# A change to a kernel

A Trainium2 kernel in raw Bass. Each change is traced through the code before it is run; then its result is given, and at the end why.

## The inputs

The reference program's inputs, by name, type and shape:

~~~text
x: float32 [32, 128, 128]
ctx_1024: float32 [32, 128, 128]
L0_attn_Wq: float32 [128, 1024]
L0_attn_Wk: float32 [128, 1024]
L0_attn_Wv: float32 [128, 1024]
L0_attn_Wo: float32 [1024, 128]
L0_attn_betas: float32 [1, 16, 1, 64]
L0_xattn_Wq: float32 [128, 128]
L0_xattn_Wk: float32 [128, 128]
L0_xattn_Wv: float32 [128, 128]
L0_ffn_Wg: float32 [128, 8]
L0_ffn_bg: float32 [8]
L0_ffn_W1: float32 [8, 128, 512]
L0_ffn_b1: float32 [8, 512]
L0_ffn_W2: float32 [8, 512, 128]
L0_ffn_b2: float32 [8, 128]
~~~

## The kernel

This version passes the check below. Parts that the changes do not touch are left out, as marked.

~~~python
from contextlib import ExitStack
import numpy as np
import concourse.bass as bass
from concourse import mybir
F32 = mybir.dt.float32
F32R = mybir.dt.float32r
U32 = mybir.dt.uint32
ALU = mybir.AluOpType
ACT = mybir.ActivationFunctionType
X = mybir.AxisListType.X
P = 128
B = 32
D = 128
H = 16
SEG = 2
L = 64
DK = 64
C = 16
J = L // H
HF = C * DK
BANK = 512
EPS = 1e-5
SM_SCALE = 1.0 / np.sqrt(DK)
E = 8
HID = 512
FT = HID // P
G = 4
# ... lines 28 to 33 stand in the diff
    head, seg = (tok % L) // J, tok // L
    z_sum = np.concatenate([(head[:, None] == np.arange(odd, L // J, 2)[None, :]) & (seg[:, None] <= 1 - n)
                            for odd in range(2) for n in range(2)], axis=1).astype(np.float32)
    half = D // 2
    scale_vec = (np.arange(0, D, 2, dtype=np.float32) + np.float32(0.4 * D)) / np.float32(1.4 * D)
    pos = np.arange(P, dtype=np.float32)
    scale = scale_vec[None, :] ** (pos / np.float32(512.0))[:, None]
    freqs = np.float32(1.0) / np.float32(10000.0) ** (np.arange(half, dtype=np.float32) / np.float32(half))
    ang = pos[:, None] * freqs[None, :]
    sin, cos = np.sin(ang), np.cos(ang)
    tabs = []
    for s in (scale, np.float32(1.0) / scale):
        for t in (cos, sin):
            tabs.append(np.repeat(t * s, 2, axis=-1).T)
    diff = pos[None, :] - pos[:, None]
    decay = np.where(diff >= 0, np.float32(0.96875) ** np.maximum(diff, 0), 0.0)
    def row(values):
        return np.tile(np.asarray(values, np.float32).reshape(1, -1), (P, 1))
    iota = row(np.arange(E))
    not_below = (tok[:, None] < tok[None, :]).astype(np.float32) - 1.0
    ones = np.ones((P, P), np.float32)
    tile_at = row(P * np.arange(NT))
    first = row(np.tile(np.arange(B) > 0, E))
# ... lines 57 to 70 stand in the diff
def run_steps(eng, step, n, peeled=1):
    for i in range(peeled):
        step(i, 0, True, i > 0)
        step(i, 1, True, True)
    with eng.Fori(peeled, n // 2) as i:
        step(i, 0, True, True)
        step(i, 1, True, True)
# ... lines 78 to 91 stand in the diff
    with eng.Fori(2, n // 2) as i:
        step(2 * i, 0)
        step(2 * i + 1, 1)
    for t in range(n, n + skew):
        step(t, t % 2)
def is_live(t, back, n):
    return not isinstance(t, int) or back <= t < n + back
def is_step(t, *values):
    return isinstance(t, int) and t in values
def norm_act(act, n, ready, sq_ready):
    act.wait_ge(ready, 3)
    act.activation(n["dev"][:, :], n["var"][:, :], ACT.Sqrt).then_inc(sq_ready, 1)
def norm_dve(dve, stats, n, ready, sq_ready):
    mean, var, rstd, tmp = (n[k][:, :] for k in ("mean", "var", "rstd", "tmp"))
    def col(c):
        return stats[:, :, c:c + 1].rearrange("p b o -> p (b o)")
    dve.tensor_tensor(mean, col(1), col(4), ALU.add)
    dve.tensor_tensor(tmp, col(1), col(4), ALU.subtract)
    dve.tensor_tensor(var, col(2), col(5), ALU.add).then_inc(ready, 1)
    dve.wait_ge(ready, 1)
    dve.tensor_scalar(mean, mean, 0.5, None, ALU.mult)
    dve.tensor_scalar(var, var, 1.0 / D, EPS, ALU.mult, ALU.add)
    dve.scalar_tensor_tensor(rstd, tmp, 0.25, tmp, ALU.mult, ALU.mult).then_inc(ready, 1)
    dve.wait_ge(ready, 2)
    dve.tensor_tensor(var, var, rstd, ALU.add).then_inc(ready, 1)
    dve.wait_ge(sq_ready, 1)
    dve.reciprocal(rstd, n["dev"][:, :]).then_inc(ready, 1)
    dve.wait_ge(ready, 4)
    dve.tensor_tensor(tmp, rstd, rstd, ALU.mult).then_inc(ready, 1)
    dve.wait_ge(ready, 5)
    dve.tensor_tensor(tmp, tmp, var, ALU.mult).then_inc(ready, 1)
    dve.wait_ge(ready, 6)
    dve.tensor_scalar(tmp, tmp, -0.5, 1.5, ALU.mult, ALU.add).then_inc(ready, 1)
    dve.wait_ge(ready, 7)
    dve.tensor_tensor(rstd, rstd, tmp, ALU.mult).then_inc(ready, 1)
    dve.wait_ge(ready, 8)
# ... lines 128 to 131 left out
def attention_phase(nc, consts, const, r_all, stats, x, Wq, Wk, Wv, Wo, betas, scratch_qv, scratch_z):
    with ExitStack() as ctx:
        def sb(name, shape):
            return ctx.enter_context(nc.sbuf_tensor(name, shape, F32))
        def sem(name):
            return ctx.enter_context(nc.semaphore(name))
        def cst(name):
            return const[:, CONST_AT[name][0]:CONST_AT[name][1]]
        w_k, w_q, w_v = (ctx.enter_context(nc.sbuf_tensor(n, [P, 2, HF], F32R)) for n in ("w_k", "w_q", "w_v"))
        w_o = sb("w_o", [P, C // 2, D])
        xT = ctx.enter_context(nc.sbuf_tensor("xT", [P, B + 1, 2, P], F32R))
# ... lines 143 to 166 left out
        banks = [ctx.enter_context(nc.psum_tensor(f"bank{i}", [P, BANK], F32)) for i in range(6)]
        proj_bank, turn_bank, score_bank = banks[0:2], banks[2:4], banks[4:6]
# ... lines 169 to 171 left out
        XL = 4
        x_loaded = [sem(f"x_loaded{i}") for i in range(XL)]
# ... lines 174 to 187 left out
        turned, qkT_evac, swap_loaded = sem("turned"), sem("qkT_evac"), sem("swap_loaded")
# ... lines 189 to 202 left out
        block = ctx.enter_context(nc.Block())
        @block.sync
        def _(sp):
            ident = slice(*CONST_AT["ident"])
# ... lines 207 to 244 left out
        def _(pool):
# ... lines 246 to 287 left out
            def step(t, p):
                if is_live(t, 2, B):
                    ungated_v(t - 2)
                    normal_q(t - 2)
                    normal_p(t - 2, 0)
                    normal_p(t - 2, 1)
                if is_live(t, 1, B):
                    sum_k(t - 1)
                if is_live(t, 0, B):
                    stage_x(t + 1, 1 - p)
            run_skewed(pool, step, B, 2)
        @block.tensor
        def _(pe):
# ... lines 301 to 660 left out
def retention_phase(nc, const, r_all, stats, ctx_in, Wq, Wk, Wv, preload):
    with ExitStack() as ctx:
        def sb(name, shape):
            return ctx.enter_context(nc.sbuf_tensor(name, shape, F32))
        def sem(name):
            return ctx.enter_context(nc.semaphore(name))
        def cst(name):
            return const[:, CONST_AT[name][0]:CONST_AT[name][1]]
# ... lines 669 to 672 left out
        norm = {n: sb("r_" + n, [P, B]) for n in ("mean", "var", "dev", "rstd", "tmp")}
# ... lines 674 to 685 left out
        dev_in, dev_out = sem("dev_in"), sem("dev_out")
# ... lines 687 to 690 left out
        projected, scaled, qh_ready, kh_ready = sem("projected"), sem("scaled"), sem("qh_ready"), sem("kh_ready")
        v_done, v_evac = sem("v_done"), sem("rv_evac")
        scored, decayed = sem("r_scored"), sem("decayed")
        out_done, r_ready, bn_done, stats_done = sem("out_done"), sem("r_ready"), sem("bn_done"), sem("stats_done")
        block = ctx.enter_context(nc.Block())
        @block.sync
        def _(sp):
            sp.dma_start(wq[:, :], Wq).then_inc(w_loaded, 16)
            sp.dma_start(wk[:, :], Wk).then_inc(w_loaded, 16)
            sp.dma_start(wv[:, :], Wv).then_inc(w_loaded, 16)
            def step(half, p, one, two):
                t = 2 * half + p
                if one:
                    if not is_step(t, 0, 1):
                        sp.wait_ge(cx_turned, t - 1)
                    sp.dma_start(cx[p][:, :, :], ctx_in[bass.ds(G * t, G)].rearrange("b p d -> p b d")).then_inc(cx_loaded[p], 16)
            run_steps(sp, step, NG)
            for target, source in preload:
                sp.dma_start(target, source).then_inc(preloaded, 16)
            sp.wait_ge(preloaded, 16 * len(preload))
        @block.gpsimd
        def _(pool):
            def step(half, p, one, two):
                t = 2 * half + p
                if one:
                    pool.wait_ge(x1_ready, t + 1)
                    pool.tensor_copy(r_all[:, bass.ds(G * t, G), :], x1[p][:, :, :]).then_inc(x1_kept, 1)
                    pool.wait_ge(scaled, 4 * t + 2)
                    if not is_step(t, 0, 1):
                        pool.wait_ge(scored, t - 1)
                    pool.tensor_tensor(qh[p][:, :, :], q_cos[:, :, :], q_sin[:, :, :], ALU.add).then_inc(qh_ready, 1)
                    pool.wait_ge(scaled, 4 * t + 4)
                    pool.tensor_tensor(kh[p][:, :, :], k_cos[:, :, :], k_sin[:, :, :], ALU.add).then_inc(kh_ready, 1)
            run_steps(pool, step, NG)
        @block.tensor
        def _(pe):
# ... lines 727 to 777 left out
        def _(act):
            norm_act(act, norm, dev_in, dev_out)
            def step(half, p, one, two):
                t = 2 * half + p
                if one:
                    act.wait_ge(cx_turned, t + 1)
                    if not is_step(t, 0):
                        act.wait_ge(v_done, t)
                    act.activation(cxT[:, :, :], bank["cxt"][:, :].rearrange("p (g t) -> p g t", g=G), ACT.Copy).then_inc(cxT_evac, 1)
                    act.wait_ge(x1_turned, t + 1)
                    act.activation(x1T[:, :, :], bank["x1t"][:, :].rearrange("p (g t) -> p g t", g=G), ACT.Copy).then_inc(x1T_evac, 1)
                    act.wait_ge(v_done, t + 1)
                    if not is_step(t, 0, 1):
                        act.wait_ge(out_done, t - 1)
                    act.activation(vh[p][:, :, :], bank["x1t"][:, :].rearrange("p (g t) -> p g t", g=G), ACT.Copy).then_inc(v_evac, 1)
            run_steps(act, step, NG)
        @block.vector
        def _(dve):
            norm_dve(dve, stats, norm, dev_in, dev_out)
            dve.wait_ge(w_loaded, 48)
            for w, rot in ((wq, wq_rot), (wk, wk_rot)):
                pairs = w[:, :].rearrange("p (i two) -> p i two", two=2)
                turned = rot[:, :].rearrange("p (i two) -> p i two", two=2)
                dve.tensor_scalar(turned[:, :, 0:1], pairs[:, :, 1:2], -1.0, None, ALU.mult).then_inc(rot_ready, 1)
                dve.tensor_copy(turned[:, :, 1:2], pairs[:, :, 0:1]).then_inc(rot_ready, 1)
            def residual(w):
# ... lines 804 to 806 left out
                dve.tensor_tensor(rb, bank["out"][:, :].rearrange("p (g t) -> p g t", g=G), rb, ALU.add).then_inc(r_ready, 1)
# ... lines 808 to 812 left out
            def step(half, p, one, two):
# ... lines 814 to 826 left out
                if two:
# ... lines 828 to 830 left out
                    dve.tensor_tensor(sc[:, :, :], bank["score"][:, :].rearrange("p (g t) -> p g t", g=G), four(cst("decay")),
                                      ALU.mult).then_inc(decayed, 1)
                if one:
                    for n, (name, table, dst) in enumerate((("q", "qcos", q_cos), ("qr", "qsin", q_sin),
# ... lines 835 to 838 left out
                        dve.tensor_tensor(dst[:, :, :], bank[name][:, :].rearrange("p (g t) -> p g t", g=G), four(cst(table)),
                                          ALU.mult).then_inc(scaled, 1)
            run_steps(dve, step, NG)
            residual(NG - 1)
def gate_phase(nc, const, r_all, x2_row, stats, top, tile_expert, token_of, row_to, biases, Wg, bg, b1, x2_rows):
    with ExitStack() as ctx:
        def sb(name, shape):
            return ctx.enter_context(nc.sbuf_tensor(name, shape, F32))
        def sem(name):
            return ctx.enter_context(nc.semaphore(name))
        def cst(name):
            return const[:, CONST_AT[name][0]:CONST_AT[name][1]]
        wg, bg_rep = sb("wg", [P, E]), sb("bg_rep", [P, E])
        norm = {n: sb("g_" + n, [P, B]) for n in ("mean", "var", "dev", "rstd", "tmp")}
        x2 = [sb(f"x2_{i}", [P, G, D]) for i in range(2)]
        x2T = [sb(f"x2T_{i}", [P, G, P]) for i in range(2)]
        logits, ex, hot = (sb(n, [P, B, E]) for n in ("logits", "ex", "hot"))
        total, index = (sb(n, [P, B]) for n in ("total", "index"))
# ... lines 857 to 860 left out
        after, expert_f = sb("after", [P, NT, E - 1]), sb("expert_f", [P, NT])
        row_of, place_f = sb("row_of", [P, E, B]), sb("place_f", [P, B])
        place, tile_u, row_u = (ctx.enter_context(nc.sbuf_tensor(n, [P, B], U32)) for n in ("place", "tile_u", "row_u"))
        in_row, in_tile = (ctx.enter_context(nc.sbuf_tensor(n, s, F32R)) for n, s in (("in_row", [P, B, P]), ("in_tile", [P, B, 2, NT])))
        at_tile = sb("at_tile", [P, B, NT])
        empty, token_at = sb("empty", [P, NT]), sb("token_at", [P, NT])
        list_bank = ctx.enter_context(nc.psum_tensor("list_bank", [P, BANK], F32))
        b1_bank = ctx.enter_context(nc.psum_tensor("b1_bank", [P, BANK], F32))
        rank_bank = ctx.enter_context(nc.psum_tensor("rank_bank", [P, 2, E, B], F32))
        turn = [ctx.enter_context(nc.psum_tensor(f"g_turn{i}", [P, BANK], F32)) for i in range(2)]
        logit_bank = [ctx.enter_context(nc.psum_tensor(f"g_logit{i}", [P, BANK], F32)) for i in range(2)]
        w_loaded, dev_in, dev_out = sem("g_w_loaded"), sem("g_dev_in"), sem("g_dev_out")
        x2_ready, x2_turned, x2T_evac, x2_kept = sem("x2_ready"), sem("x2_turned"), sem("x2T_evac"), sem("x2_kept")
        gated, logit_ready = sem("gated"), sem("logit_ready")
# ... lines 875 to 881 stand in the diff
        def by_expert(t):
            return t.rearrange("p b e -> p e b")
        @block.sync
        def _(sp):
# ... lines 886 to 896 stand in the diff
            pe.transpose(b1_bank[:, 0:E * FT], b1_rows[:, :], cst("ident")[0:E * FT, 0:E * FT]).then_inc(b1_turned, 1)
            def step(half, p, one, two):
                t = 2 * half + p
                u = t - 1
                q = 1 - p
                if one:
                    pe.wait_ge(x2_ready, t + 1)
                    if not is_step(t, 0, 1):
                        pe.wait_ge(x2T_evac, t - 1)
                    for i in range(G):
                        last = pe.transpose(turn[p][:, i * P:(i + 1) * P], x2[p][:, i, :], cst("ident"))
                    last.then_inc(x2_turned, 1)
                if two:
                    pe.wait_ge(x2T_evac, u + 1)
                    if not one:
                        pe.wait_ge(logit_ready, u - 1)
                    for i in range(G):
                        last = pe.matmul(logit_bank[q][:, i * E:(i + 1) * E], x2T[q][:, i, :], wg[:, :], start=True, stop=True)
                    last.then_inc(gated, 1)
# ... lines 916 to 918 left out
            pe.matmul(rank_bank[:, 0, :, :], cst("not_below"), by_expert(hot[:, :, :]), start=True, stop=True).then_inc(ranked, 1)
            for b in range(B):
# ... lines 921 to 925 left out
                last = pe.matmul(list_bank[:, 0:2 * NT], in_row[:, b, :], in_tile[:, b, :, :].rearrange("p o t -> p (o t)"), start=(b == 0), stop=(b == B - 1))
            last.then_inc(listed, 1)
        @block.scalar
        def _(act):
            norm_act(act, norm, dev_in, dev_out)
            def step(half, p, one, two):
                t = 2 * half + p
                if one:
                    act.wait_ge(x2_turned, t + 1)
                    if not is_step(t, 0, 1):
                        act.wait_ge(gated, t - 1)
                    act.activation(x2T[p][:, :, :], turn[p][:, :].rearrange("p (g t) -> p g t", g=G), ACT.Copy).then_inc(x2T_evac, 1)
# ... lines 938 to 943 stand in the diff
                act.activation(in_tile[:, half_b, 1, :], at_tile[:, half_b, :], ACT.Copy, scale=cst("token")).then_inc(token_ready, 1)
        @block.gpsimd
        def _(pool):
            def step(half, p, one, two):
# ... lines 948 to 954 stand in the diff
                dims = [P, B // 2, NT]
                pool.wait_ge(placed, i + 1)
                pool.tensor_tensor(in_tile[:, half_b, 0, :], at_tile[:, half_b, :],
                                   cst("batch")[:, half_b].unsqueeze(2).to_broadcast(dims), ALU.mult).then_inc(in_tile_ready, 1)
        @block.vector
        def _(dve):
            norm_dve(dve, stats, norm, dev_in, dev_out)
            dve.wait_ge(w_loaded, 48)
            dve.wait_ge(b1_turned, 1)
            dve.tensor_copy(biases[:, :, 0:FT], b1_bank[:, 0:E * FT].rearrange("p (e f) -> p e f", f=FT)).then_inc(b1_kept, 1)
            def add_bias(w, p):
                dve.wait_ge(gated, w + 1)
                dve.tensor_tensor(logits[:, bass.ds(G * w, G), :], logit_bank[p][:, 0:G * E].rearrange("p (g e) -> p g e", e=E),
                                  bg_rep[:, :].unsqueeze(1).to_broadcast([P, G, E]), ALU.add).then_inc(logit_ready, 1)
            def step(half, p, one, two):
                t = 2 * half + p
                if one:
                    if not is_step(t, 0, 1):
                        dve.wait_ge(x2_turned, t - 1)
                        dve.wait_ge(x2_kept, t - 1)
                    for i in range(G):
                        b = G * t + i
                        last = dve.tensor_scalar(x2[p][:, i, :], r_all[:, bass.ds(b, 1), :].rearrange("p o d -> p (o d)"),
                                                 norm["mean"][:, bass.ds(b, 1)], norm["rstd"][:, bass.ds(b, 1)], ALU.subtract, ALU.mult)
                    last.then_inc(x2_ready, 1)
                if not is_step(t, 0, 1):
                    add_bias(t - 2, p)
            run_steps(dve, step, NG)
            add_bias(NG - 1, (NG - 1) % 2)
            def bc(t):
                return t[:, :].unsqueeze(2).to_broadcast([P, B, E])
            iota = cst("iota").unsqueeze(1).to_broadcast([P, B, E])
            dve.wait_ge(logit_ready, NG)
            dve.tensor_reduce(top[:, :], logits[:, :, :], X, ALU.max).then_inc(done, 1)
            dve.wait_ge(done, 1)
            dve.tensor_tensor(hot[:, :, :], logits[:, :, :], bc(top), ALU.is_equal).then_inc(done, 1)
            dve.wait_ge(done, 2)
            dve.scalar_tensor_tensor(hot[:, :, :], hot[:, :, :], -float(E), iota, ALU.mult, ALU.add).then_inc(done, 1)
            dve.wait_ge(done, 3)
            dve.tensor_reduce(index[:, :], hot[:, :, :], X, ALU.min).then_inc(done, 1)
# ... lines 995 to 1026 stand in the diff
                    dims = [P, B // 2, NT]
                    dve.tensor_tensor(at_tile[:, s, :], cst("tile_at").unsqueeze(1).to_broadcast(dims),
                                      tile_u[:, s].unsqueeze(2).to_broadcast(dims), ALU.is_equal).then_inc(placed, 1)
# ... lines 1030 to 1055 stand in the diff
        def sem(name):
            return ctx.enter_context(nc.semaphore(name))
        def cst(name):
            return const[:, CONST_AT[name][0]:CONST_AT[name][1]]
        def two(name, shape):
            return [sb(f"{name}{i}", shape) for i in range(2)]
# ... lines 1062 to 1077 stand in the diff
        @block.sync
        def _(sp):
            def step(t, k, i):
                if not is_step(t, NT):
# ... lines 1082 to 1106 stand in the diff
            def turn(t, k, i):
# ... lines 1108 to 1114 stand in the diff
                one, two = not is_step(t, NT), not is_step(t, 0)
# ... lines 1116 to 1142 stand in the diff
                act.wait_ge(hid, 2 * t + part + 1)
                if part == 0 and not is_step(t, 0, 1):
                    act.wait_ge(y_done, t - 1)
# ... lines 1146 to 1157 stand in the diff
                dve.wait_ge(turned, t + 1)
# ... lines 1159 to 1247 stand in the diff
        r_all = ctx.enter_context(nc.sbuf_tensor("r_all", [P, B, D], F32))
# ... lines 1249 to 1256 stand in the diff
        top = ctx.enter_context(nc.sbuf_tensor("top", [P, B], F32))
        tile_expert, token_of, row_to = (ctx.enter_context(nc.sbuf_tensor(n, [P, NT], U32)) for n in ("tile_expert", "token_of", "row_to"))
# ... lines 1259 to 1268 stand in the diff
def kernel(**inputs):
    import numpy as _np
    import concourse.bacc as _bacc
    from concourse import mybir as _mybir
    from concourse.bass_utils import run_bass_kernel_spmd as _run
    nc = _bacc.Bacc("TRN2", target_bir_lowering=False, num_devices=1)
    arrays, args = {}, []
    for name in _NAMES:
        a = _np.ascontiguousarray(inputs[name])
        arrays[f"in_{name}_dram"] = a
        args.append(nc.dram_tensor(f"in_{name}_dram", a.shape, _mybir.dt.from_np(a.dtype), kind="ExternalInput").ap())
# ... lines 1280 to 1286 left out
~~~

## The check

Each version is built for the chip and then run in the instruction-level simulator with its race detector on. The run must end, and the outputs must be finite and agree with the reference within bounds. A version can fail by a data race, a semaphore race, a deadlock, NaN or inf, wrong values, a read of memory that it has not written, or a refusal by the build. The simulator fills memory that was never written with NaN and refuses most reads of bytes that still belong to an earlier tile.

## Change 1, to the kernel above

~~~diff
--- before.py
+++ after.py
@@ -28,6 +28,10 @@
 NG = B // G
 NT = B + E - 1
 WHOLE = 0xFFFFFF80
+EMPTY = 2.0 * P * B
+RING = 8
+LAG = 15
+ROOT = float(0x5F3759DF)
 def shape_constants():
     ident = np.eye(P, dtype=np.float32)
     tok = np.arange(P)
@@ -57,14 +61,13 @@
     batch = row(np.arange(B) + 1)
     token = tok[:, None].astype(np.float32)
     lane = row(np.arange(P))
-    spare_row = P * B + tok[:, None] + P * np.arange(NT)[None, :]
-    cols = [ident, z_sum] + tabs + [decay, iota, not_below, ones, tile_at, first, batch, token, spare_row, lane]
+    cols = [ident, z_sum] + tabs + [decay, iota, not_below, ones, tile_at, first, batch, token, lane]
     return np.ascontiguousarray(np.concatenate(cols, axis=1).astype(np.float32))
 CONST_AT = {}
 _at = 0
 for _n, _w in (("ident", P), ("z_sum", SEG * H), ("qcos", P), ("qsin", P), ("kcos", P), ("ksin", P),
                ("decay", P), ("iota", E), ("not_below", P), ("ones", P),
-               ("tile_at", NT), ("first", E * B), ("batch", B), ("token", 1), ("spare_row", NT), ("lane", P)):
+               ("tile_at", NT), ("first", E * B), ("batch", B), ("token", 1), ("lane", P)):
     CONST_AT[_n] = (_at, _at + _w)
     _at += _w
 NCONST = _at
@@ -78,14 +81,14 @@
     if n % 2:
         step(n // 2, 0, True, True)
     step(n // 2, n % 2, False, True)
-def run_fours(eng, step, n):
-    for t in range(4):
-        step(t, t, 0)
-    with eng.Fori(1, n // 4) as i:
-        for k in range(4):
-            step(4 * i + k, k, i)
-    for t in range(n - n % 4, n + 1):
-        step(t, t % 4, t // 4)
+def run_tiles(eng, step):
+    for t in range(2 * RING):
+        step(t, t % RING, t // RING)
+    with eng.Fori(2, NT // RING) as i:
+        for k in range(RING):
+            step(RING * i + k, k, i)
+    for t in range(NT - NT % RING, NT + 1):
+        step(t, t % RING, t // RING)
 def run_skewed(eng, step, n, skew):
     for t in range(4):
         step(t, t % 2)
@@ -875,7 +878,7 @@
         done, exp_done = sem("gate_done"), sem("gate_exp")
         b1_turned, b1_kept = sem("b1_turned"), sem("b1_kept")
         hot_ready, shifted, ranked, placed = sem("hot_ready"), sem("g_shifted"), sem("ranked"), sem("placed")
-        x2_stored = sem("x2_stored")
+        x2_stored, top_ready, top_kept = sem("x2_stored"), sem("top_ready"), sem("top_kept")
         in_row_ready, in_tile_ready, listed = sem("in_row_ready"), sem("in_tile_ready"), sem("listed")
         token_ready = sem("token_ready")
         block = ctx.enter_context(nc.Block())
@@ -886,11 +889,10 @@
             sp.dma_start(wg[:, :], Wg).then_inc(w_loaded, 16)
             sp.dma_start(bg_rep[:, :], bg.rearrange("(o e) -> o e", o=1).to_broadcast([P, E])).then_inc(w_loaded, 16)
             sp.dma_start(b1_rows[:, :], b1.rearrange("e (f p) -> (e f) p", p=P)).then_inc(w_loaded, 16)
-            for g in range(NG):
-                sp.wait_ge(x2_kept, g + 1)
-                sp.dma_start(x2_rows[G * g * P:(G * g + G) * P, :].rearrange("(b p) d -> p b d", p=P),
-                             x2_row[:, G * g:G * g + G, :]).then_inc(x2_stored, 16)
-            sp.wait_ge(x2_stored, 16 * NG)
+            sp.wait_ge(x2_kept, NG)
+            sp.wait_ge(top_kept, 1)
+            sp.dma_start(x2_rows.rearrange("(b p) d -> p b d", p=P), x2_row[:, :, :]).then_inc(x2_stored, 16)
+            sp.wait_ge(x2_stored, 16)
         @block.tensor
         def _(pe):
             pe.wait_ge(w_loaded, 48)
@@ -938,6 +940,8 @@
             run_steps(act, step, NG)
             act.wait_ge(shifted, 1)
             act.activation(ex[:, :, :], logits[:, :, :], ACT.Exp).then_inc(exp_done, 1)
+            act.wait_ge(top_ready, 1)
+            act.activation(x2_row[:, :, D:].rearrange("p b o -> p (b o)"), top[:, :], ACT.Copy).then_inc(top_kept, 1)
             for i in range(2):
                 half_b = slice(i * B // 2, (i + 1) * B // 2)
                 act.wait_ge(placed, i + 1)
@@ -948,7 +952,7 @@
                 t = 2 * half + p
                 if one:
                     pool.wait_ge(x2_ready, t + 1)
-                    pool.tensor_copy(x2_row[:, bass.ds(G * t, G), :], x2[p][:, :, :]).then_inc(x2_kept, 1)
+                    pool.tensor_copy(x2_row[:, bass.ds(G * t, G), 0:D], x2[p][:, :, :]).then_inc(x2_kept, 1)
             run_steps(pool, step, NG)
             for i in range(2):
                 half_b = slice(i * B // 2, (i + 1) * B // 2)
@@ -995,32 +999,36 @@
             dve.wait_ge(done, 4)
             dve.scalar_tensor_tensor(hot[:, :, :], iota, -float(E), bc(index), ALU.add, ALU.is_equal).then_inc(hot_ready, 1)
             dve.tensor_tensor(logits[:, :, :], logits[:, :, :], bc(top), ALU.subtract).then_inc(shifted, 1)
+            dve.wait_ge(exp_done, 1)
+            dve.tensor_reduce(total[:, :], ex[:, :, :], X, ALU.add).then_inc(done, 1)
+            dve.wait_ge(done, 5)
+            dve.reciprocal(top[:, :], total[:, :]).then_inc(top_ready, 1)
             dve.wait_ge(ranked, 1)
             dve.tensor_tensor_scan(upto_batch[:, :, :].rearrange("p e b -> p (e b)"), cst("first"),
                                    rank_bank[:, 1, :, :].rearrange("p e b -> p (e b)"), 0.0, ALU.mult, ALU.add).then_inc(done, 1)
-            dve.wait_ge(done, 5)
+            dve.wait_ge(done, 6)
             last_of = upto_batch[:, :, B - 1:].rearrange("p e o -> p (e o)")
             dve.tensor_scalar(padded[:, :], last_of, P - 1.0, None, ALU.add).then_inc(done, 1)
             dve.tensor_tensor(row_of[:, :, :], upto_batch[:, :, :], rank_bank[:, 0, :, :], ALU.add).then_inc(done, 1)
-            dve.wait_ge(done, 6)
+            dve.wait_ge(done, 7)
             dve.tensor_scalar(tiles[:, :], padded[:, :], WHOLE, None, ALU.bitwise_and).then_inc(done, 1)
-            dve.wait_ge(done, 8)
+            dve.wait_ge(done, 9)
             dve.tensor_tensor_scan(tile_end[:, :], cst("ones")[:, 0:E], tiles[:, :], 0.0, ALU.mult, ALU.add).then_inc(done, 1)
-            dve.wait_ge(done, 9)
+            dve.wait_ge(done, 10)
             dve.tensor_tensor(tile_start[:, :], tile_end[:, :], tiles[:, :], ALU.subtract).then_inc(done, 1)
-            dve.wait_ge(done, 10)
+            dve.wait_ge(done, 11)
             dve.tensor_tensor(row_of[:, :, :], row_of[:, :, :], tile_start[:, :].unsqueeze(2).to_broadcast([P, E, B]),
                               ALU.add).then_inc(done, 1)
-            dve.wait_ge(done, 11)
+            dve.wait_ge(done, 12)
             dve.tensor_tensor(row_of[:, :, :], row_of[:, :, :], by_expert(hot[:, :, :]), ALU.mult).then_inc(done, 1)
-            dve.wait_ge(done, 12)
+            dve.wait_ge(done, 13)
             dve.tensor_reduce(place_f[:, :], row_of[:, :, :].rearrange("p e b -> p b e"), X, ALU.add).then_inc(done, 1)
-            dve.wait_ge(done, 13)
+            dve.wait_ge(done, 14)
             dve.tensor_copy(place[:, :], place_f[:, :]).then_inc(done, 1)
-            dve.wait_ge(done, 14)
+            dve.wait_ge(done, 15)
             dve.tensor_scalar(tile_u[:, :], place[:, :], WHOLE, None, ALU.bitwise_and).then_inc(done, 1)
             dve.tensor_scalar(row_u[:, :], place[:, :], P - 1, None, ALU.bitwise_and).then_inc(done, 1)
-            dve.wait_ge(done, 16)
+            dve.wait_ge(done, 17)
             for g in range(NG):
                 if g % (NG // 2) == 0:
                     s = slice(G * g, G * g + B // 2)
@@ -1030,26 +1038,21 @@
                 s = slice(G * g, G * g + G)
                 dve.tensor_tensor(in_row[:, s, :], cst("lane").unsqueeze(1).to_broadcast([P, G, P]),
                                   row_u[:, s].unsqueeze(2).to_broadcast([P, G, P]), ALU.is_equal).then_inc(in_row_ready, 1)
-            dve.wait_ge(exp_done, 1)
-            dve.tensor_reduce(total[:, :], ex[:, :, :], X, ALU.add).then_inc(done, 1)
             dve.tensor_tensor(after[:, :, :], cst("tile_at").unsqueeze(2).to_broadcast([P, NT, E - 1]),
                               tile_end[:, 0:E - 1].unsqueeze(1).to_broadcast([P, NT, E - 1]), ALU.is_ge).then_inc(done, 1)
-            dve.wait_ge(done, 17)
-            dve.reciprocal(top[:, :], total[:, :])
             dve.wait_ge(done, 18)
             dve.tensor_reduce(expert_f[:, :], after[:, :, :], X, ALU.add).then_inc(done, 1)
             dve.wait_ge(done, 19)
             dve.tensor_copy(tile_expert[:, :], expert_f[:, :])
             dve.wait_ge(listed, 1)
             dve.tensor_copy(token_at[:, :], list_bank[:, NT:2 * NT])
-            dve.tensor_scalar(empty[:, :], list_bank[:, 0:NT], 0.0, None, ALU.is_equal).then_inc(done, 1)
+            dve.tensor_scalar(empty[:, :], list_bank[:, 0:NT], 0.0, EMPTY, ALU.is_equal, ALU.mult).then_inc(done, 1)
             dve.wait_ge(done, 20)
             dve.scalar_tensor_tensor(token_at[:, :], list_bank[:, 0:NT], float(P), token_at[:, :], ALU.mult, ALU.add).then_inc(done, 1)
-            dve.scalar_tensor_tensor(empty[:, :], cst("spare_row"), float(P), empty[:, :], ALU.add, ALU.mult).then_inc(done, 1)
-            dve.wait_ge(done, 22)
+            dve.wait_ge(done, 21)
             dve.tensor_scalar(token_of[:, :], token_at[:, :], -float(P), 0.0, ALU.add, ALU.max)
             dve.scalar_tensor_tensor(row_to[:, :], token_at[:, :], -float(P), empty[:, :], ALU.add, ALU.add)
-def expert_phase(nc, const, W1, w2, biases, tile_expert, token_of, row_to, x2_rows, y_rows):
+def expert_phase(nc, const, W1, w2, biases, tile_expert, token_of, row_to, x2_rows, out_rows):
     with ExitStack() as ctx:
         def sb(name, shape):
             return ctx.enter_context(nc.sbuf_tensor(name, shape, F32))
@@ -1062,16 +1065,21 @@
         def banks(name):
             return [ctx.enter_context(nc.psum_tensor(f"{name}{i}", [P, BANK], F32)) for i in range(2)]
         y = sb("y", [P, NT, D])
-        xs = [sb(f"xs{i}", [P, D]) for i in range(4)]
+        xs = [sb(f"xs{i}", [P, D + 1]) for i in range(RING)]
         w1_cur = [sb(f"w1_cur{i}", [P, HID]) for i in range(4)]
         xT, hT = two("e_xT", [P, P]), two("hT", [P, FT, P])
+        stats = sb("e_stats", [P, NT + 1, 6])
+        mean, var, tmp = (two("e_" + n, [P, G]) for n in ("mean", "var", "tmp"))
+        rstd, less = two("e_rstd", [P, G]), two("e_less", [P, G])
+        bits = [ctx.enter_context(nc.sbuf_tensor(f"e_bits{i}", [P, G], U32)) for i in range(2)]
         turn_bank, y_bank = banks("e_turn"), banks("y_bank")
         h_bank = [banks("h_bank_a"), banks("h_bank_b")]
-        x_loaded = [sem(f"xs_loaded{i}") for i in range(4)]
+        x_loaded = [sem(f"xs_loaded{i}") for i in range(RING)]
         w1_loaded = [sem(f"w1_loaded{i}") for i in range(4)]
         turned, xT_evac = sem("e_turned"), sem("e_xT_evac")
         hid, hid_done = sem("hid"), sem("hid_done")
-        y_done, y_kept, stored = sem("y_done"), sem("y_kept"), sem("y_stored")
+        y_done, y_added, y_summed, measured = sem("y_done"), sem("y_added"), sem("y_summed"), sem("e_measured")
+        chain, normed, scaled, stored = sem("e_chain"), sem("e_normed"), sem("e_scaled"), sem("y_stored")
         block = ctx.enter_context(nc.Block())
         def expert_of(eng, t):
             return eng.value_load(tile_expert[0:1, bass.ds(t, 1)], min_val=0, max_val=E - 1)
@@ -1082,25 +1090,25 @@
                     e = expert_of(sp, t)
                     if not is_step(t, 0, 1, 2, 3):
                         sp.wait_ge(hid, 2 * (t - 3))
-                    sp.dma_start(w1_cur[k][:, :], W1[bass.ds(e, 1)].rearrange("o d h -> d (o h)")).then_inc(w1_loaded[k], 16)
-            run_fours(sp, step, NT)
+                    sp.dma_start(w1_cur[k % 4][:, :], W1[bass.ds(e, 1)].rearrange("o d h -> d (o h)")).then_inc(w1_loaded[k % 4], 16)
+            run_tiles(sp, step)
         @block.gpsimd
         def _(pool):
             def gather(t):
+                if t >= RING:
+                    pool.wait_ge(y_summed, t - RING + 1)
+                    pool.wait_ge(turned, t - RING + 1)
+                pool.indirect_dma_start(xs[t % RING][:, :], None, x2_rows,
+                                        bass.IndirectOffsetOnAxis(ap=token_of[:, t:t + 1], axis=0)).then_inc(x_loaded[t % RING], 16)
+            def scatter(t):
+                pool.wait_ge(scaled, t + 1)
+                pool.indirect_dma_start(out_rows, bass.IndirectOffsetOnAxis(ap=row_to[:, t:t + 1], axis=0), y[:, t, :], None,
+                                        bounds_check=P * B - 1, oob_is_err=False).then_inc(stored, 16)
+            for t in range(NT + LAG):
                 if t < NT:
-                    if t > 3:
-                        pool.wait_ge(turned, t - 3)
-                    pool.indirect_dma_start(xs[t % 4][:, :], None, x2_rows,
-                                            bass.IndirectOffsetOnAxis(ap=token_of[:, t:t + 1], axis=0)).then_inc(x_loaded[t % 4], 16)
-            def scatter(t):
-                pool.wait_ge(y_kept, t + 1)
-                pool.indirect_dma_start(y_rows, bass.IndirectOffsetOnAxis(ap=row_to[:, t:t + 1], axis=0),
-                                        y[:, t, :], None).then_inc(stored, 16)
-            for t in range(6):
-                gather(t)
-            for t in range(NT):
-                gather(t + 6)
-                scatter(t)
+                    gather(t)
+                if t >= LAG:
+                    scatter(t - LAG)
             pool.wait_ge(stored, 16 * NT)
         @block.tensor
         def _(pe):
@@ -1108,7 +1116,7 @@
                 pe.wait_ge(x_loaded[k], 16 * (i + 1))
                 if not is_step(t, 0, 1):
                     pe.wait_ge(xT_evac, t - 1)
-                pe.transpose(turn_bank[k % 2][:, 0:P], xs[k][:, :], cst("ident")).then_inc(turned, 1)
+                pe.transpose(turn_bank[k % 2][:, 0:P], xs[k][:, 0:D], cst("ident")).then_inc(turned, 1)
             turn(0, 0, 0)
             def step(t, k, i):
                 p, u, q = k % 2, t - 1, 1 - k % 2
@@ -1116,27 +1124,27 @@
                 if two:
                     e = expert_of(pe, u)
                 if one:
-                    pe.wait_ge(w1_loaded[k], 16 * (i + 1))
+                    pe.wait_ge(w1_loaded[k % 4], 16 * (RING // 4 * i + k // 4 + 1))
                     pe.wait_ge(xT_evac, t + 1)
                     if not is_step(t, 0, 1):
                         pe.wait_ge(hid_done, FT * (t - 1))
                     for part in range(2):
                         for f in range(FT // 2 * part, FT // 2 * (part + 1)):
-                            last = pe.matmul(h_bank[p][part][:, f * P:(f + 1) * P], w1_cur[k][:, f * P:(f + 1) * P], xT[p][:, :],
+                            last = pe.matmul(h_bank[p][part][:, f * P:(f + 1) * P], w1_cur[k % 4][:, f * P:(f + 1) * P], xT[p][:, :],
                                              start=True, stop=True)
                         last.then_inc(hid, 1)
                         if part == 0 and not is_step(t, NT - 1):
-                            turn(t + 1, (k + 1) % 4, i + (k + 1) // 4)
+                            turn(t + 1, (k + 1) % RING, i + (k + 1) // RING)
                 if two:
                     if not is_step(t, 1, 2):
-                        pe.wait_ge(y_kept, u - 1)
+                        pe.wait_ge(y_added, u - 1)
                     pe.wait_ge(hid_done, FT * (u + 1))
                     for f in range(FT):
                         last = pe.matmul(y_bank[q][:, 0:D], hT[q][:, f, :],
                                          w2[:, bass.ds(e, 1), f, :].rearrange("p o d -> p (o d)"),
                                          start=(f == 0), stop=(f == FT - 1))
                     last.then_inc(y_done, 1)
-            run_fours(pe, step, NT)
+            run_tiles(pe, step)
         @block.scalar
         def _(act):
             def hidden(t, p, part, e):
@@ -1146,12 +1154,21 @@
                 for f in range(FT // 2 * part, FT // 2 * (part + 1)):
                     act.activation(hT[p][:, f, :], h_bank[p][part][:, f * P:(f + 1) * P], ACT.Silu,
                                    bias=biases[:, bass.ds(e, 1), f:f + 1].rearrange("p o d -> p (o d)")).then_inc(hid_done, 1)
+            def normalise(v, c, h, group):
+                if c == 0:
+                    act.wait_ge(normed, group + 1)
+                act.activation(y[:, bass.ds(v, 1), :].rearrange("p o d -> p (o d)"), y[:, bass.ds(v, 1), :].rearrange("p o d -> p (o d)"),
+                               ACT.Identity, scale=rstd[h][:, c:c + 1], bias=less[h][:, c:c + 1]).then_inc(scaled, 1)
             def step(t, k, i):
                 if not is_step(t, NT):
                     e = expert_of(act, t)
-                    for part in range(2):
-                        hidden(t, k % 2, part, e)
-            run_fours(act, step, NT)
+                    hidden(t, k % 2, 0, e)
+                    hidden(t, k % 2, 1, e)
+                if not is_step(t, *range(8)):
+                    normalise(t - 8, k % G, k // G, 2 * i + k // G - 2)
+            run_tiles(act, step)
+            for v in range(NT - 7, NT):
+                normalise(v, v % G, v // G % 2, v // G)
         @block.vector
         def _(dve):
             def evac(t, p):
@@ -1159,89 +1176,79 @@
                 if not is_step(t, 0, 1):
                     dve.wait_ge(hid, 2 * (t - 1))
                 dve.tensor_copy(xT[p][:, :], turn_bank[p][:, 0:P]).then_inc(xT_evac, 1)
-            def keep(u, q):
+            def add(u, q):
                 e = expert_of(dve, u)
                 dve.wait_ge(y_done, u + 1)
                 dve.tensor_tensor(y[:, bass.ds(u, 1), :].rearrange("p o d -> p (o d)"), y_bank[q][:, 0:D],
-                                  biases[:, bass.ds(e, 1), FT:].rearrange("p o d -> p (o d)"), ALU.add).then_inc(y_kept, 1)
+                                  biases[:, bass.ds(e, 1), FT:].rearrange("p o d -> p (o d)"), ALU.add).then_inc(y_added, 1)
+            def keep(u, k):
+                yu = y[:, bass.ds(u, 1), :].rearrange("p o d -> p (o d)")
+                dve.wait_ge(y_added, u + 1)
+                dve.scalar_tensor_tensor(yu, yu, xs[k][:, D:], xs[k][:, 0:D], ALU.mult, ALU.add).then_inc(y_summed, 1)
+                dve.wait_ge(y_summed, u + 1)
+                dve.bn_stats(stats[:, bass.ds(u, 1), :].rearrange("p o d -> p (o d)"),
+                             y[:, bass.ds(u, 1), :].rearrange("p o d -> p (o d)")).then_inc(measured, 1)
+            def spread(u, base, h, at):
+                def col(c):
+                    return stats[:, bass.ds(base, G), c:c + 1].rearrange("p b o -> p (b o)")
+                dve.wait_ge(measured, u + 1)
+                dve.tensor_tensor(mean[h][:, :], col(1), col(4), ALU.add)
+                dve.tensor_tensor(tmp[h][:, :], col(1), col(4), ALU.subtract)
+                dve.tensor_tensor(var[h][:, :], col(2), col(5), ALU.add).then_inc(chain, 1)
+                dve.wait_ge(chain, at + 1)
+                dve.tensor_scalar(mean[h][:, :], mean[h][:, :], 0.5, None, ALU.mult)
+                dve.tensor_scalar(var[h][:, :], var[h][:, :], 1.0 / D, EPS, ALU.mult, ALU.add)
+                dve.scalar_tensor_tensor(tmp[h][:, :], tmp[h][:, :], 0.25, tmp[h][:, :], ALU.mult, ALU.mult).then_inc(chain, 1)
+                dve.wait_ge(chain, at + 2)
+                dve.tensor_tensor(var[h][:, :], var[h][:, :], tmp[h][:, :], ALU.add).then_inc(chain, 1)
+            def guess(u, h, at):
+                if not is_step(u, 4, 8):
+                    dve.wait_ge(scaled, u - 8)
+                dve.wait_ge(chain, at + 3)
+                dve.tensor_scalar(bits[h][:, :], var[h][:, :].bitcast(U32), 1, None, ALU.logical_shift_right).then_inc(chain, 1)
+                dve.wait_ge(chain, at + 4)
+                dve.tensor_scalar(rstd[h][:, :].bitcast(U32), bits[h][:, :], -1.0, ROOT, ALU.mult, ALU.add).then_inc(chain, 1)
+            def polish(h, at):
+                dve.wait_ge(chain, at)
+                dve.tensor_tensor(tmp[h][:, :], rstd[h][:, :], rstd[h][:, :], ALU.mult).then_inc(chain, 1)
+                dve.wait_ge(chain, at + 1)
+                dve.tensor_tensor(tmp[h][:, :], tmp[h][:, :], var[h][:, :], ALU.mult).then_inc(chain, 1)
+                dve.wait_ge(chain, at + 2)
+                dve.tensor_scalar(tmp[h][:, :], tmp[h][:, :], -0.5, 1.5, ALU.mult, ALU.add).then_inc(chain, 1)
+                dve.wait_ge(chain, at + 3)
+                dve.tensor_tensor(rstd[h][:, :], rstd[h][:, :], tmp[h][:, :], ALU.mult).then_inc(chain, 1)
+            def finish(h, at):
+                dve.wait_ge(chain, at)
+                dve.scalar_tensor_tensor(less[h][:, :], mean[h][:, :], -1.0, rstd[h][:, :], ALU.mult, ALU.mult).then_inc(normed, 1)
+            def norm(part, u, base, h, at):
+                if part == 0:
+                    spread(u, base, h, at)
+                elif part == 1:
+                    guess(u, h, at)
+                    polish(h, at + 5)
+                elif part == 2:
+                    polish(h, at + 9)
+                else:
+                    polish(h, at + 13)
+                    finish(h, at + 17)
+            CHAIN = 17
             evac(0, 0)
             def step(t, k, i):
-                q = 1 - k % 2
                 if not is_step(t, NT - 1, NT):
-                    evac(t + 1, q)
+                    evac(t + 1, 1 - k % 2)
                 if not is_step(t, 0):
-                    keep(t - 1, q)
-            run_fours(dve, step, NT)
-def finish_phase(nc, r_all, x2_row, stats, top, y_rows, out):
-    with ExitStack() as ctx:
-        def sb(name, shape):
-            return ctx.enter_context(nc.sbuf_tensor(name, shape, F32))
-        def sem(name):
-            return ctx.enter_context(nc.semaphore(name))
-        y_tok = sb("y_tok", [P, B, D])
-        norm = {n: sb("o_" + n, [P, B]) for n in ("mean", "var", "dev", "rstd", "tmp")}
-        o = sb("o", [P, B, D])
-        y_loaded = [sem(f"y_loaded{g}") for g in range(NG)]
-        added, added_pool, stats_done, scaled = sem("f_added"), sem("f_added_pool"), sem("f_stats"), sem("f_scaled")
-        dev_in, dev_out, stored = sem("f_dev_in"), sem("f_dev_out"), sem("o_stored")
-        o_ready, o_ready_pool = sem("o_ready"), sem("o_ready_pool")
-        pool_adds = tuple(range(2, NG, 3))
-        pool_norms = (NG // 2,)
-        block = ctx.enter_context(nc.Block())
-        def normalise(eng, g, done):
-            for b in range(G * g, G * g + G):
-                last = eng.tensor_scalar(o[:, b, :], r_all[:, b, :], norm["mean"][:, b:b + 1], norm["rstd"][:, b:b + 1],
-                                         ALU.subtract, ALU.mult)
-            last.then_inc(done, 1)
-        @block.sync
-        def _(sp):
-            for g in range(NG):
-                b = G * g
-                sp.dma_start(y_tok[:, b:b + G, :], y_rows[b * P:(b + G) * P, :].rearrange("(b p) d -> p b d", p=P)).then_inc(y_loaded[g], 16)
-            ready = {o_ready: 0, o_ready_pool: 0}
-            for g in range(NG):
-                by = o_ready_pool if g in pool_norms else o_ready
-                ready[by] += 1
-                sp.wait_ge(by, ready[by])
-                sp.dma_start(out[G * g:G * g + G].rearrange("b p d -> p b d"), o[:, G * g:G * g + G, :]).then_inc(stored, 16)
-            sp.wait_ge(stored, 16 * NG)
-        @block.scalar
-        def _(act):
-            norm_act(act, norm, dev_in, dev_out)
-        @block.gpsimd
-        def _(pool):
-            for n, g in enumerate(pool_adds):
-                s = slice(G * g, G * g + G)
-                pool.wait_ge(y_loaded[g], 16)
-                pool.tensor_tensor(y_tok[:, s, :], y_tok[:, s, :], top[:, s].unsqueeze(2).to_broadcast([P, G, D]), ALU.mult).then_inc(scaled, 1)
-                pool.wait_ge(scaled, n + 1)
-                pool.tensor_tensor(r_all[:, s, :], y_tok[:, s, :], x2_row[:, s, :], ALU.add).then_inc(added_pool, 1)
-            pool.wait_ge(dev_in, 8)
-            for g in pool_norms:
-                normalise(pool, g, o_ready_pool)
-        @block.vector
-        def _(dve):
-            own = others = 0
-            for g in range(NG):
-                if g in pool_adds:
-                    others += 1
-                    dve.wait_ge(added_pool, others)
-                else:
-                    dve.wait_ge(y_loaded[g], 16)
-                    for b in range(G * g, G * g + G):
-                        last = dve.scalar_tensor_tensor(r_all[:, b, :], y_tok[:, b, :], top[:, b:b + 1], x2_row[:, b, :],
-                                                        ALU.mult, ALU.add)
-                    last.then_inc(added, 1)
-                    own += 1
-                    dve.wait_ge(added, own)
-                for b in range(G * g, G * g + G):
-                    last = dve.bn_stats(stats[:, b, :], r_all[:, b, :])
-                last.then_inc(stats_done, 1)
-            dve.wait_ge(stats_done, NG)
-            norm_dve(dve, stats, norm, dev_in, dev_out)
-            for g in range(NG):
-                if g not in pool_norms:
-                    normalise(dve, g, o_ready)
+                    j = k - 1 + RING
+                    add(t - 1, 1 - k % 2)
+                    keep(t - 1, j % RING)
+                    if not is_step(t, 1, 2, 3):
+                        j = k - 4 + RING
+                        norm(j % G, t - 1, t - 4, j // G % 2, CHAIN * (2 * i + j // G - 2))
+            run_tiles(dve, step)
+            last = NT // G
+            for part in range(1 + (NT - 4) % G, G):
+                norm(part, NT - 1, G * (last - 1), (last - 1) % 2, CHAIN * (last - 1))
+            for part in range(G):
+                norm(part, NT - 1, G * last, last % 2, CHAIN * last)
 def build(nc, x, context, Wq, Wk, Wv, Wo, betas, xWq, xWk, xWv, Wg, bg, W1, b1, W2, b2, consts, out):
     with ExitStack() as ctx:
         const = ctx.enter_context(nc.sbuf_tensor("const", [P, NCONST], F32))
@@ -1249,8 +1256,7 @@
         stats = ctx.enter_context(nc.sbuf_tensor("stats", [P, B, 6], F32))
         scratch_qv = nc.dram_tensor("scratch_qv", (B + 1, P, C, 2 * DK), F32, kind="Internal").ap()
         scratch_z = nc.dram_tensor("scratch_z", (B + 1, 2, SEG, H // 2, DK), F32, kind="Internal").ap()
-        x2_rows = nc.dram_tensor("x2_rows", (B * P, D), F32, kind="Internal").ap()
-        y_rows = nc.dram_tensor("y_rows", ((B + NT) * P, D), F32, kind="Internal").ap()
+        x2_rows = nc.dram_tensor("x2_rows", (B * P, D + 1), F32, kind="Internal").ap()
         attention_phase(nc, consts, const, r_all, stats, x, Wq, Wk, Wv, Wo, betas, scratch_qv, scratch_z)
         w2 = ctx.enter_context(nc.sbuf_tensor("w2", [P, E, FT, D], F32))
         biases = ctx.enter_context(nc.sbuf_tensor("biases", [P, E, FT + D], F32))
@@ -1259,10 +1265,9 @@
         preload = ((w2[:, :, :, :], W2.rearrange("e (f p) d -> p e f d", p=P)),
                    (biases[:, :, FT:], b2.rearrange("(o e) d -> o e d", o=1).to_broadcast([P, E, D])))
         retention_phase(nc, const, r_all, stats, context, xWq, xWk, xWv, preload)
-        x2_row = ctx.enter_context(nc.sbuf_tensor("x2_row", [P, B, D], F32))
+        x2_row = ctx.enter_context(nc.sbuf_tensor("x2_row", [P, B, D + 1], F32))
         gate_phase(nc, const, r_all, x2_row, stats, top, tile_expert, token_of, row_to, biases, Wg, bg, b1, x2_rows)
-        expert_phase(nc, const, W1, w2, biases, tile_expert, token_of, row_to, x2_rows, y_rows)
-        finish_phase(nc, r_all, x2_row, stats, top, y_rows, out)
+        expert_phase(nc, const, W1, w2, biases, tile_expert, token_of, row_to, x2_rows, out.rearrange("b p d -> (b p) d"))
 _NAMES = ["x", "ctx_1024", "L0_attn_Wq", "L0_attn_Wk", "L0_attn_Wv", "L0_attn_Wo", "L0_attn_betas",
           "L0_xattn_Wq", "L0_xattn_Wk", "L0_xattn_Wv", "L0_ffn_Wg", "L0_ffn_bg", "L0_ffn_W1", "L0_ffn_b1",
           "L0_ffn_W2", "L0_ffn_b2"]
~~~

### Trace

1. Hunks in order.
- Constants: adds EMPTY = 8192, RING = 8, LAG = 15 and ROOT; the column `spare_row` leaves both `cols` and CONST_AT.
- `run_fours` becomes `run_tiles`, in groups of 8 with 16 peeled steps.
- Gate: new `top_ready` and `top_kept`; one store of `x2_row`, now [P, B, D+1]; ACT copies `top` into column D; the softmax sum moves ahead of the scan, so `done` renumbers; `empty` becomes 8192 or 0.
- Expert: `xs` has 8 slots of [P, 129]; new `e_stats` [P, 40, 6], `mean/var/tmp/rstd/less/bits` in two halves; semaphores `y_added`, `y_summed`, `e_measured`, `e_chain`, `e_normed`, `e_scaled`; w1 indices k % 4; Pool gather and scatter with a bound; ACT `normalise`; DVE `add`, `keep`, `norm` and a tail.
- `finish_phase` and `y_rows` go; output is scattered to `out`.

2. Loop cover. NT = 32 + 8 - 1 = 39. `run_tiles` runs t = 0..15, then i = 2, 3 gives 16..31, then `range(39 - 7, 40)` gives 32..39. Each t occurs once, with k = t % 8 and i = t // 8. The w1 wait `16 * (RING // 4 * i + k // 4 + 1)` is 16 * (t // 4 + 1): t = 13 gives 16 * 4, its fourth load in slot 1. The reload waits `hid` at 2(t-3), which covers tile t-4. Both agree.

3. Gate counts. `total` takes `done` to 5, the scan 6, padded and row_of 7 and 8, tiles 9, tile_end 10, tile_start 11, row_of 12 and 13, place_f 14, place 15, tile_u and row_u 16 and 17, after 18, expert_f 19, empty 20, token_at 21. Every printed wait matches its producer. Could the reciprocal overwrite `top` while the subtract reads it? DVE first waits `exp_done`, and ACT waited `shifted`, which the subtract increments. Could ACT and DVE block each other? ACT waits `top_ready` before `placed`; DVE raises them in that order and needs only Exp first, so no.

4. Store and addresses. Pool writes columns 0:D and ACT column D of `x2_row`; SP waits `x2_kept` at NG and `top_kept` at 1 before its single DMA. Rows are 129 floats on both sides of the gather. A used slot gives (b+1)*128 + token - 128 = b*128 + token. An unused one gives 0 - 128 + 8192 = 8064, above the bound 4095 with `oob_is_err=False`, and token_of becomes 0. Each output row gets one write.

5. `xs` reuse. `gather(8)` waits `y_summed` 1 and `turned` 1, the two readers of tile 0. DVE reads `xs[k]` with no `x_loaded` wait of its own, but `y_added` follows `y_done`, which follows the hidden matmuls and the transpose, which waited `x_loaded`. In `keep`, j % 8 = (k-1) % 8 names slot (t-1) % 8.

6. Pool's cycle. Iteration t gathers t and scatters t-15. Scatter of t-15 needs ACT step t-7, which needs DVE step t-8 at the latest. The gather needs DVE step t-7. PE needs gather t+1 only in step t. All dependencies go back in t, so no deadlock appears.

7. Norm indices. Step 4 runs part 0 with base 0, h = 0, at = 0; step 8 has j = 4, h = 1, at = 17; step 20 (i = 2, k = 4) has j = 8, group 4, h = 0, at = 68. The chain gains 3 in `spread`, 2 in `guess`, 4 in each of three `polish` calls: 17 = CHAIN. ACT at t uses group (t-8)//4 and h = k // 4, the same parity. Group g finishes in DVE step 4g+7 and ACT wants it in step 4g+8.

8. The new arithmetic. The shift has U32 input and output and is separate from the fp32 multiply-add. The halved bit pattern is below 2^30 and ROOT is near 1.6e9, so the result is positive. The Trainium skill's VectorE page says integers pass through fp32, exact only below 2^24; the rounding is tens of units in the pattern, negligible beside the guess's own error, and three Newton steps remove it. ACT Identity takes [P, 1] scale and bias.

9. Tail of the stats. `last` = 39 // 4 = 9. `range(1 + 35 % 4, 4)` is empty, as step 39 already ran part 3 of group 8. The final loop runs group 9, base 36, and `spread` reads stats[36:40]. Who writes row 39? `keep` ends at u = 38, so nobody under that name. Is it NaN? Counted from the end of `x2_row`, row 39 begins at roughly 19968 + 4128 + 8192 + 1024 + 4096 + 936 = 38344 bytes. In the gate, counting about 1.7 KiB for the tensors of the left-out lines, `in_tile` covers roughly 33000 to 43000, and both its halves were written with finite nonnegative values. So the bytes probably hold old finite data, which feeds column 3 of the last group; `normalise` uses only c = 0..2 there. The read is a blemish and might be refused, but NaN is unlikely.

10. Reuse of `rstd[h]` and `less[h]`. ACT reads them in `normalise`; DVE overwrites them two groups later. The guard is `dve.wait_ge(scaled, u - 8)`. For group g in the loop, part 1 runs at t = 4g+5, u = 4g+4, so the wait is 4g-4, exactly all tiles of group g-2. For g = 2: u = 12, wait 4, tiles 0..3. For g = 8: u = 36, wait 28, tiles 24..27. Skipping u = 4 and 8 is right, as those halves have no earlier reader. Inside the loop this closes.

11. The same guard in the tail. `norm(part, NT - 1, G * last, last % 2, CHAIN * last)` passes u = 38 for group 9, where the loop's formula would pass 40. The wait is `scaled` ≥ 30, so only tiles 0..29 are done. Group 7, also h = 1, has tiles 28..31 and needs 32. Tiles 30 and 31 read `rstd[1][:, 2:3]`, `rstd[1][:, 3:4]` and the matching `less[1]` columns.

12. Does something else order those readers? DVE's last `add(38)` waits `y_done` 39, so PE had `hid_done` 156, meaning ACT's `hidden(38)` is complete. But in ACT step 38 `normalise(30)` comes after `hidden(38)`, and `normalise(31)` is in step 39. Neither is covered. Step 39 on DVE works on group 8 and has no `scaled` wait; `measured` and `chain` are raised by DVE alone. In the other direction ACT's tile 30 and 31 reads waited only on `normed` 8, and the next wait, 9, is for tile 32. So the tail's `guess` writes all four columns of `rstd[1]`, and `polish` and `finish` write `rstd[1]` and `less[1]`, with no semaphore path after the two ACT reads.

13. Weighing. The gate, ring, chain and scatter counts hold. The unordered DVE write of `rstd[1]` against ACT's reads for tiles 30 and 31 exists on every schedule as a missing ordering, even where ACT happens to be early. The stale row 39 is read slightly earlier but holds finite bytes that no output uses. The forecast is a data race between Vector and Scalar in the expert phase tail.

Verdict before the run: it fails with a data race (chance of passing: 13 in 100).

### Result

The version read memory that it had not written, or went out of bounds.

~~~text
RuntimeError: Attempt to read data for sbuf tensor e_stats (id: 124) accessed memory that's potentially conflicting with
  - in_tile (line 867, 
~~~

## Trying a fix

Step 9 found it: group 9's `spread` reads `e_stats` rows 36 to 39, and nobody writes row 39, whose bytes still belong to `in_tile` (message line 867). Steps 11 and 12 also hold: the tail waits for `scaled` 30 where 32 is needed. Both are mended.

~~~diff
--- before.py
+++ after.py
@@ -1192,5 +1192,5 @@
                 def col(c):
                     return stats[:, bass.ds(base, G), c:c + 1].rearrange("p b o -> p (b o)")
-                dve.wait_ge(measured, u + 1)
+                dve.wait_ge(measured, u + 2)
                 dve.tensor_tensor(mean[h][:, :], col(1), col(4), ALU.add)
                 dve.tensor_tensor(tmp[h][:, :], col(1), col(4), ALU.subtract)
@@ -1233,4 +1233,5 @@
                     finish(h, at + 17)
             CHAIN = 17
+            dve.tensor_copy(stats[:, NT, :], cst("ones")[:, 0:6]).then_inc(measured, 1)
             evac(0, 0)
             def step(t, k, i):
@@ -1249,5 +1250,5 @@
                 norm(part, NT - 1, G * (last - 1), (last - 1) % 2, CHAIN * (last - 1))
             for part in range(G):
-                norm(part, NT - 1, G * last, last % 2, CHAIN * last)
+                norm(part, NT - 1 if part == 0 else G * (last + 1), G * last, last % 2, CHAIN * last)
 def build(nc, x, context, Wq, Wk, Wv, Wo, betas, xWq, xWk, xWv, Wg, bg, W1, b1, W2, b2, consts, out):
     with ExitStack() as ctx:
~~~

Row 39 gets finite ones first, and its count makes every `measured` wait u + 2, ending at 40 of 40. The tail's `guess` gets 40 and waits for `scaled` 32, which ACT reaches at tile 31 without needing group 9, so no deadlock appears. No space is added. The remaining risk is a further fault hidden by the refused read, such as in the bit-pattern arithmetic or the bounded scatter; passing is more likely. Chance of passing: 77 in 100.

The patched version passed the check.

The pass confirms that the refused read of row 39 is gone. It does not prove the `scaled` hunk, since no run reported that race or tested the hunk alone, and the patched version was not run on a chip. By the code the patch cures both: row 39 is written first, and tile 31's read comes before `guess`. Writing row 39 changes no output and serves only the check; the `scaled` hunk adds an order that a chip could miss. It costs one DVE copy and gives up no part of the change.

## Why change 1 failed

The rule that decides is in the check's text: most reads of bytes that still belong to an earlier tile are refused, whatever they hold, and this one was. Before the change no group was partial: `finish_phase` took statistics of [P, B] at once, and all B rows of `stats` had been written by `bn_stats`.

No output depended on row 39: the arithmetic stays within a column, and tiles 36, 37 and 38 use columns 0, 1 and 2. By this code a chip would only compute an unused fourth column, even from NaN, so the reported read does no harm there. The missing order on `scaled` could harm a chip; the failing run did not report it.

The trace in hindsight. Step 9 found the place, and even the earlier owner `in_tile`, then asked mainly whether the value would be NaN: "The read is a blemish and might be refused, but NaN is unlikely." The check goes by whose bytes are read, so finite old bytes could not close the question.

Step 13 repeated the error. It noted that the row "is read slightly earlier" and yet put the race first. In the printed tail, part 0 calls `spread` before part 1 calls `guess`, so the refused read comes first.

Steps 10 to 12 recount correctly. The patched version passes `G * (last + 1)` = 40 to `guess`, hence a wait for 32. It keeps `NT - 1` in part 0, where the wait for u + 2 = 40 is exactly the final count of `measured`: one copy and 39 `bn_stats`. The counts in steps 3 and 7 also hold.

To carry over. When a change groups tiles and the count is not a multiple of the group, list the rows the last group reads against the rows written; under this check an unwritten row can fail the run even if its bytes are finite and its result unused. Recompute the last group's wait counts separately, because a tail call may pass a different tile number from the loop's.
